# A change to a kernel

A Trainium2 kernel in raw Bass. Each change is traced through the code before it is run; then its result is given, and at the end why.

## The inputs

From the reference program:

~~~python
kernel_name = 'mk_gnn_resnorm_d4_gnn_r8_f93c7e'
~~~

The reference program's inputs, by name, type and shape:

~~~text
x: float32 [6250, 128]
src: int32 [106250]
dst: int32 [106250]
edge_type_40: int32 [106250]
L0_gnn_rFeatures: float32 [40, 128]
L0_gnn_relation_weights: float32 [40, 128, 128]
L0_gnn_loop_weight: float32 [128, 128]
L1_gnn_W: float32 [128, 256]
L1_gnn_att_src: float32 [4, 64]
L1_gnn_att_dst: float32 [4, 64]
L1_gnn_bias: float32 [256]
L1_gnn_fc_w: float32 [256, 128]
L1_gnn_fc_b: float32 [128]
L2_gnn_W_proj: float32 [128, 128]
L2_gnn_score_src: float32 [1, 4, 32]
L2_gnn_score_tgt: float32 [1, 4, 32]
L2_gnn_W_skip: float32 [128, 128]
L2_gnn_bias: float32 [128]
~~~

## The kernel

This version passes the check below. Parts that the changes do not touch are left out, as marked.

~~~python
import concourse.bass as bass
from concourse import mybir
from contextlib import ExitStack
fp32 = mybir.dt.float32
bf16 = mybir.dt.bfloat16
i32 = mybir.dt.int32
u8 = mybir.dt.uint8
ALU = mybir.AluOpType
ACT = mybir.ActivationFunctionType
AX = mybir.AxisListType
DVE_ENGINE = [mybir.EngineType.DVE]
PE_ENGINE = [mybir.EngineType.PE]
P = 128
D = 128
N = 6250
E = 106250
R = 40
HEADS = 4
F1 = 64
F2 = 32
CAPS, CD = 8, 16
ROUTINGS = 6
NT = -(-N // P)
NTP = NT + 1
NP = NTP * P
LAST = N - (NT - 1) * P
EJ = -(-E // P)
ELAST = E - (P - 1) * EJ
SU = 16
EJP = -(-EJ // SU) * SU
NCH = -(-(EJ + NT) // 16) * 16
CQ = 4
NQ = NCH // CQ
RING = 4
SLOTS = P * NCH
NPAIR = -(-((EJ + NT - 1 + NT) // 2) // 16) * 16
# ... lines 37 to 42 stand in the diff
            tiles.load(k + tiles.offset, 1)
        for off, fn in stages:
            if 0 <= k + off < count:
                fn(k + off, (k + off) % RING)
    first, last = 2, (count - 4) // RING
    for k in range(-4, first * RING):
        peeled(k)
    def turn(i):
        if tiles is not None:
            tiles.load(i * RING + tiles.offset, RING)
        for s in range(RING):
            for off, fn in stages:
                fn(i * RING + (s + off), (s + off) % RING)
    if straight:
        for i in range(first, last):
            turn(i)
    else:
        with eng.Fori(first, last) as i:
            turn(i)
    for k in range(last * RING, count + 4):
        peeled(k)
def gnn_resnorm_kernel(nc, x_in, src_in, dst_in, type_in, rfeat, relw, loopw,
                       w1, att_s, att_d, bias1, fcw, fcb,
                       wproj, sc_s, sc_t, wskip, bias2, out):
    ctx = ExitStack()
    with ctx:
        def sb(name, shape, dt, where=ctx):
            return where.enter_context(nc.sbuf_tensor(name, shape, dt))
        def sem(name, where=None):
            if where is None:
                return ctx.enter_context(nc.semaphore(name))
            where.sems.append(nc.alloc_semaphore(name))
            return where.sems[-1]
        class Phase(ExitStack):
            def __init__(self):
                super().__init__()
                self.sems = []
            def __exit__(self, *exc):
                if self.sems and exc[0] is None:
                    nc.clear_and_free_semaphores(self.sems)
                    nc.all_engine_barrier()
                return super().__exit__(*exc)
        s_tick = sem("waits_taken")
        ps = ctx.enter_context(nc.psum_tensor("ps", [P, 8, 512], fp32))
# ... lines 87 to 102 left out
        pair_tile = sb("pair_tile", [1, NPAIR], i32)
        pair_at = sb("pair_at", [1, NPAIR], i32)
        pair_ok = sb("pair_ok", [P, NPAIR, 2], fp32)
# ... lines 106 to 108 left out
        with Phase() as ph:
# ... lines 110 to 113 left out
            GRP = R * D // 512
            WRAP = 2
            UN = 4
# ... lines 117 to 152 left out
            pair_past = sb("pair_past", [NT, NPAIR + 1], fp32, ph)
            odd_past = sb("odd_past", [P, NPAIR + 1], fp32, ph)
            pair_tmp = sb("pair_tmp", [1, NPAIR], fp32, ph)
# ... lines 156 to 199 left out
            with nc.Block() as block:
                @block.sync
                def _(sp):
# ... lines 203 to 223 left out
                    flat = rfeat.rearrange("r d -> (r d)").unsqueeze(0)
                    sp.dma_start(rf_b[:, 0:R * D], flat.broadcast_to([P, R * D])).then_inc(s_w, 16)
                    sp.dma_start(rf_b[:, R * D:], flat[:, 0:WRAP * 512].broadcast_to([P, WRAP * 512])).then_inc(s_w, 16)
                    sp.wait_ge(s_w, 48)
                    for m in range(GROUPS):
                        sp.wait_ge(s_yc, m + 1)
                        for t, col, at, width in pieces(m):
                            sp.dma_start(y_view[t:t + 1, :, col:col + width].rearrange("t p w -> (t p) w"),
                                         y_out[:, m % YS, at:at + width]).then_inc(s_yo[m % YS], 16)
# ... lines 233 to 255 left out
                def _(dve):
                    v = nc.vector
                    n = [0]
                    def link(ins):
                        n[0] += 1
                        ins.then_inc(s_v, 1)
                        dve.wait_ge(s_v, n[0])
# ... lines 263 to 288 left out
                    link(v.scalar_tensor_tensor(out=tmp_f[:], in0=rank[:], scalar=float(R),
                                                in1=tmp_f[:], op0=ALU.mult, op1=ALU.add))
# ... lines 291 to 301 left out
                    link(v.tensor_tensor_scan(ends[:], onesf[:, 0:NT], nch_f[:], 0.0, ALU.mult, ALU.add))
                    link(v.tensor_tensor(run[:], ends[:], nch_f[:], ALU.subtract))
                    link(v.tensor_scalar(run[:], run[:], float(P), -1.0, ALU.mult, ALU.add))
                    link(v.tensor_tensor(base[:], ps[:, 6, 64:64 + NT], run[:], ALU.add))
                    v.nop().then_inc(s_base, 1)
                    def scan(t, a, b, out):
                        v.tensor_tensor_scan(out, one.broadcast_to([P, b - a]), eq[:, t, a:b], base[:, t:t + 1],
                                             ALU.mult, ALU.add).then_inc(s_scan, 1)
# ... lines 310 to 314 left out
                    def rows(a, b):
# ... lines 316 to 321 left out
                        link(v.scalar_tensor_tensor(out=rank[:, w], in0=tmp_f[:, w], scalar=float(NCH),
                                                    in1=rank[:, w], op0=ALU.mult, op1=ALU.add))
                        link(v.tensor_scalar(tmp_f[:, w], tile_b[:, w], float(NT), None, ALU.is_ge))
                        link(v.scalar_tensor_tensor(out=tmp_f[:, w], in0=own_row[:, w], scalar=float(SLOTS),
                                                    in1=tmp_f[:, w], op0=ALU.add, op1=ALU.mult))
# ... lines 327 to 371 left out
                    link(v.scalar_tensor_tensor(out=odd[:], in0=npr_f[:], scalar=2.0, in1=nch_f[:],
                                                op0=ALU.mult, op1=ALU.subtract))
                    v.tensor_tensor_scan(pair_ends[:], onesf[:, 0:NT], npr_f[:], 0.0, ALU.mult, ALU.add)\
# ... lines 375 to 378 left out
                    v.tensor_scalar(pair_past[:], chunk_no[:, 0:NPAIR + 1], pair_col[:, 0:1], None, ALU.is_ge)\
                     .then_inc(s_pp, 1)
                    dve.wait_ge(s_pt, 1)
                    link(v.tensor_copy(pair_tile[:], ps[0:1, 7, 0:NPAIR]))
                    link(v.tensor_copy(odd_past[:], ps[:, 0, 0:NPAIR + 1]))
                    v.nop().then_inc(s_free, 1)
                    link(v.scalar_tensor_tensor(out=pair_tmp[:], in0=chunk_no[0:1, 0:NPAIR], scalar=2.0,
                                                in1=odd_past[0:1, 0:NPAIR], op0=ALU.mult, op1=ALU.subtract))
                    link(v.tensor_scalar(pair_at[:], pair_tmp[:], float(NCH - 2), None, ALU.min))
                    link(v.memset(pair_ok[:], 1.0))
                    link(v.scalar_tensor_tensor(out=pair_ok[:, :, 1], in0=odd_past[:, 0:NPAIR], scalar=1.0,
                                                in1=odd_past[:, 1:NPAIR + 1], op0=ALU.add, op1=ALU.subtract))
                    dve.wait_ge(s_w, 48)
                    for m in range(GROUPS):
# ... lines 393 to 395 left out
                        at = UN * m % GRP * 512
                        v.tensor_tensor(y_out[:, m % YS, :],
                                        ps[:, m % 2 * UN:m % 2 * UN + UN, :].rearrange("p a w -> p (a w)"),
                                        rf_b[:, at:at + UN * 512], ALU.add).then_inc(s_yc, 1)
                @block.scalar
                def _(act):
                    for t in range(NA):
# ... lines 403 to 405 left out
                        nc.scalar.activation(junk[:], eq[:, t, :], ACT.Copy, accum_out=cnt[:, t:t + 1])\
                          .then_inc(s_cnt_a, 1)
                    for m in range(XG):
                        a, b = 4 * m, min(4 * m + 4, NTP)
                        act.wait_ge(s_xtp, m + 1)
                        nc.scalar.activation(x_t[:, a * P:b * P], ps[:, 6 + m % 2, 0:(b - a) * P], ACT.Copy)\
                          .then_inc(s_xt, 1)
                @block.tensor
                def _(pe):
# ... lines 415 to 444 left out
                    nc.tensor.matmul(ps[0:1, 7, 0:NPAIR], onesf[0:NT, 0:1], pair_past[:, 0:NPAIR],
                                     start=True, stop=True)
                    nc.tensor.matmul(ps[:, 0, 0:NPAIR + 1], odd_rows[:], pair_past[:], start=True, stop=True)\
# ... lines 448 to 513 left out
        class Tiles:
# ... lines 515 to 522 left out
            def __getitem__(self, at):
                s, c = at
                return self.regs[((s - self.offset) % RING) * CQ + c] if self.quads > 1 else self.regs[c]
        class TilesAhead:
# ... lines 527 to 537 left out
            def __getitem__(self, at):
                q, c = at
# ... lines 540 to 549 left out
        def normalizer(name, ph):
# ... lines 551 to 558 left out
            def dve_part(dve, link):
                v = nc.vector
                link(v.tensor_reduce(mean[:], x_sb[:], AX.X, ALU.add))
                link(v.tensor_scalar(mean[:], mean[:], 1.0 / D, None, ALU.mult))
# ... lines 563 to 566 left out
                v.tensor_scalar(var[:], var[:], 1.0 / D, 1e-5, ALU.mult, ALU.add).then_inc(s_var, 1)
                dve.wait_ge(s_std, 1)
                link(v.reciprocal(std[:], std[:]))
                link(v.tensor_tensor(x_sb[:], x_sb[:], std[:].unsqueeze(2).broadcast_to([P, NTP, D]), ALU.mult))
# ... lines 571 to 578 left out
            def link(ins):
                count[0] += 1
                ins.then_inc(s, 1)
                dve.wait_ge(s, base + count[0])
# ... lines 583 to 676 left out
        def dense_layer(name, ph, first, k, f, fc_in, fc_b, h_b, w_in, s_in, d_in, skip_in, skip_b,
# ... lines 678 to 730 left out
            with nc.Block() as block:
# ... lines 732 to 757 left out
                def _(dve):
                    v = nc.vector
                    link = linker(dve, s_l)
                    if first:
# ... lines 762 to 765 left out
                        link(v.reciprocal(den[:], den[:]))
                    else:
                        link(v.reciprocal(den[:], acc[:, :, k * D:k * D + HEADS]))
                    for a, b in PIECES:
                        if first:
                            v.tensor_tensor(feats[:, a:b, :], acc[:, a:b, 0:D],
                                            den[:, a:b, :].broadcast_to([P, b - a, D]), ALU.mult).then_inc(s_h, 1)
                        else:
                            v.tensor_tensor(feats[:, a:b, :].rearrange("p t (h f) -> p t h f", h=HEADS),
                                            acc[:, a:b, 0:k * D].rearrange("p t (h f) -> p t h f", h=HEADS),
                                            den[:, a:b, :].unsqueeze(3).broadcast_to([P, b - a, HEADS, k * D // HEADS]),
                                            ALU.mult).then_inc(s_h, 1)
# ... lines 778 to 781 left out
                    link(v.tensor_tensor(attw[:], att[:], wts[:, 0:hf].unsqueeze(1).broadcast_to([P, 2, hf]), ALU.mult))
# ... lines 783 to 793 left out
                    def centre(p):
# ... lines 795 to 797 left out
                        link(v.tensor_scalar(mean[:, a:b], mean[:, a:b], 1.0 / D, None, ALU.mult))
# ... lines 799 to 801 left out
                    def variance(p):
# ... lines 803 to 805 left out
                        v.tensor_scalar(var[:, a:b], var[:, a:b], 1.0 / D, 1e-5, ALU.mult, ALU.add).then_inc(s_var, 1)
                    def scale(p):
                        a, b = PIECES[p]
                        dve.wait_ge(s_std, p + 1)
                        link(v.reciprocal(std[:, a:b], std[:, a:b]))
                        dve.wait_ge(s_cen, p + 1)
                        v.tensor_tensor(x_sb[:, a:b, :], x_sb[:, a:b, :],
                                        std[:, a:b].unsqueeze(2).broadcast_to([P, b - a, D]), ALU.mult)\
# ... lines 814 to 864 left out
                def _(act):
                    def turned(g):
# ... lines 867 to 870 left out
                        for n in range(k):
                            out_ap = st_a[:, g % 2, n, 0:(b - a) * P]
                            in_ap = ps[:, turn_a[g % 2 * k + n], 0:(b - a) * P]
                            if first:
                                nc.scalar.activation(out_ap, in_ap, ACT.Copy).then_inc(s_sa, 1)
# ... lines 876 to 885 left out
                    def x_turned(g):
# ... lines 887 to 890 left out
                        nc.scalar.activation(st_b[:, g % 2, 0:(b - a) * P], ps[:, turn_b[g % 2], 0:(b - a) * P], ACT.Copy)\
# ... lines 892 to 970 left out
        def source_maximum(name, f, t_tab, keep_tab, most):
# ... lines 972 to 974 left out
            with Phase() as ph:
# ... lines 976 to 999 left out
                with nc.Block() as block:
# ... lines 1001 to 1026 left out
                    def _(dve):
# ... lines 1028 to 1039 left out
                        v.tensor_scalar(far[:], ident[:].unsqueeze(1).broadcast_to([P, HEADS, P]), -BIG, None,
                                        ALU.mult).then_inc(s_ini, 1)
# ... lines 1042 to 1064 left out
                    def _(act):
                        def pack(q, s):
# ... lines 1067 to 1069 left out
                            nc.scalar.activation(parts[:, s, :].rearrange("p (c w) -> p c w", w=HP),
                                                 ring[:, s].bitcast(bf16)[:, :, 2 * W:2 * RW], ACT.Copy)\
                              .then_inc(s_pack, 1)
                        def line(q, s):
# ... lines 1074 to 1076 left out
                            nc.scalar.activation(lines[:, s, :], turned(s), ACT.Copy).then_inc(s_line, 1)
# ... lines 1078 to 1101 left out
        def target_rows(name, ph, a_src, a_dst, most, exp_n, own):
# ... lines 1103 to 1107 left out
            with nc.Block() as block:
                @block.vector
                def _(dve):
# ... lines 1111 to 1115 left out
                    link(v.scalar_tensor_tensor(out=own[:], in0=own[:], scalar=0.2, in1=own[:],
                                                op0=ALU.mult, op1=ALU.max))
                    link(v.tensor_tensor(most[:], most[:], a_dst[:], ALU.add))
                    m = both[:, :, HEADS:2 * HEADS]
                    link(v.scalar_tensor_tensor(out=m, in0=most[:], scalar=0.2, in1=most[:],
                                                op0=ALU.mult, op1=ALU.max))
# ... lines 1122 to 1124 left out
                def _(act):
                    act.wait_ge(s_m, 1)
                    nc.scalar.activation(own[:], own[:], ACT.Exp).then_inc(s_g, 1)
        def attend_pairs(name, f, t_tab, keep_tab, exp_n, own):
# ... lines 1129 to 1132 left out
            NO = NPAIR // OP
            OC = 2 * OP
            ZR, HR, WR, MS = 4, 8, 2, 3
            HB_AHEAD = 2
            with Phase() as ph:
# ... lines 1138 to 1143 left out
                most_ok = sb(f"caps_{name}", [P, 2 * NPAIR], fp32, ph)
# ... lines 1145 to 1152 left out
                s_e = sem(f"exponentials_{name}", ph)
# ... lines 1154 to 1164 left out
                def hot_bytes(g, at):
                    return hb[:, g % HR].rearrange("p a c w -> p (a c) w")[:, :, at:at + P]
# ... lines 1167 to 1170 left out
                def score_of(g):
                    at = OC * 2 * HEADS
                    return ps[:, 6 + g % 2, at:at + OC * HEADS].rearrange("p (c h) -> p c h", h=HEADS)
                with nc.Block() as block:
# ... lines 1175 to 1202 left out
                    def _(pool):
                        for g in range(NO):
                            pool.wait_ge(s_e, g + 1)
                            if g >= MS:
                                pool.wait_ge(s_sum, (g - MS + 1) * OP)
                            nc.gpsimd.tensor_tensor(
                                msg[:, g % MS, :, 0:hf].rearrange("p c (h f) -> p c h f", f=f),
                                rows_of(g)[:, :, 0:hf].rearrange("p c (h f) -> p c h f", f=f),
                                msg[:, g % MS, :, hf:W].unsqueeze(3).broadcast_to([P, OC, HEADS, f]), ALU.mult)\
                              .then_inc(s_msg, 1)
                    @block.vector
                    def _(dve):
                        v = nc.vector
                        v.tensor_scalar(most_ok[:], pair_ok[:].rearrange("p a c -> p (a c)"), -1.0, BIG,
                                        ALU.add, ALU.mult).then_inc(s_ini, 1)
                        dve.wait_ge(s_ini, 1)
                        def sent(g):
                            dve.wait_ge(s_exp, g + 1)
                            if g >= 2:
                                dve.wait_ge(s_e, g - 1)
# ... lines 1223 to 1230 left out
                        def score_low(g):
                            dve.wait_ge(s_s, 6 * g + 2)
                            v.tensor_scalar(low[:, g % 2], score_of(g), 0.2, None, ALU.mult).then_inc(s_s, 1)
# ... lines 1234 to 1244 left out
                        def begin():
                            dve.wait_ge(s_own, 16)
                            a = acc[:, :, 0:hf].rearrange("p t (h f) -> p t h f", f=f)
                            v.tensor_tensor(a, a, own[:].unsqueeze(3).broadcast_to([P, NTP, HEADS, f]), ALU.mult)\
# ... lines 1249 to 1283 left out
                        dve.wait_ge(s_acc, NPAIR)
                    @block.scalar
                    def _(act):
                        def widen(g):
# ... lines 1288 to 1290 left out
                            nc.scalar.activation(wide[:, g % WR], hot_bytes(g, 0), ACT.Copy).then_inc(s_wide, 1)
                        def exponential(g):
# ... lines 1293 to 1295 left out
                            nc.scalar.activation(msg[:, g % MS, :, hf:W], score_of(g), ACT.Exp).then_inc(s_e, 1)
                        def hot(g):
                            if g >= WR:
                                act.wait_ge(s_sum, (g - 1) * OP)
                            nc.scalar.activation(hots[:, g % WR], hot_bytes(g, P), ACT.Copy).then_inc(s_hot, 1)
# ... lines 1301 to 1338 left out
        def attend_batches(name, f, t_tab, a_dst, last_neg, top_neg):
# ... lines 1340 to 1342 left out
            BC = 16
            NB = NCH // BC
            ZR, HR, WR, NR = 3, 3, 2, 4
            GROUPS = ((0, 3), (3, 6), (6, 9), (9, 12), (12, 14), (14, 16))
            NG = len(GROUPS)
            with Phase() as ph:
# ... lines 1349 to 1377 left out
                s_e = sem(f"exponentials_{name}", ph)
# ... lines 1379 to 1382 left out
                def sums(c):
                    bank, at = (c // 3, c % 3) if c < 12 else (4 + (c - 12) // 2, c % 2)
                    return ps[:, bank, at * W:(at + 1) * W]
# ... lines 1386 to 1397 left out
                with nc.Block() as block:
# ... lines 1399 to 1416 left out
                    def _(dve):
# ... lines 1418 to 1426 left out
                        def scores(b):
# ... lines 1428 to 1435 left out
                            if b >= WR:
                                dve.wait_ge(s_e, b - WR + 1)
                            v.tensor_scalar(low[:, b % WR], sent, 0.2, None, ALU.mult).then_inc(s_sc, 1)
# ... lines 1439 to 1450 left out
                        def messages(b):
                            dve.wait_ge(s_f, b + 1)
                            for c0 in range(0, BC, BC // 2):
                                c = slice(c0, c0 + BC // 2)
                                v.tensor_tensor(
# ... lines 1456 to 1458 left out
                                    .broadcast_to([P, BC // 2, HEADS, f]), ALU.mult)\
                                 .then_inc(s_m, 1)
                        tiles = TilesAhead(DVE_ENGINE)
                        def add(b, n):
                            dve.wait_ge(s_sum, NG * b + n + 1)
                            s = b % NR
                            for c in range(*GROUPS[n]):
                                at = b * BC + c
                                tile = tiles[at // CQ, at % CQ]
                                a = acc[:, bass.ds(tile, 1), 0:W].rearrange("p t w -> p (t w)")
                                if at:
                                    dve.wait_ge(s_acc, at)
                                if c == 0:
                                    v.scalar_tensor_tensor(out=a, in0=a, scalar=fade[:, s:s + 1], in1=sums(c),
                                                           op0=ALU.mult, op1=ALU.add).then_inc(s_acc, 1)
                                else:
                                    v.tensor_tensor(a, sums(c), a, ALU.add).then_inc(s_acc, 1)
                                if at:
                                    dve.wait_ge(s_last, at)
# ... lines 1478 to 1494 left out
                        at = (NB - 1) % NR
                        v.tensor_copy(top_neg[:], neg[:, at:at + 1]).then_inc(s_l, 1)
                    @block.scalar
                    def _(act):
                        def widen(b):
# ... lines 1500 to 1502 left out
                            nc.scalar.activation(wide[:, b % WR], hb[:, b % HR, :, 0:P], ACT.Copy).then_inc(s_wide, 1)
                        def shift(b):
                            s, before = b % NR, (b - 1) % NR
                            act.wait_ge(s_bc, b + 1)
                            nc.scalar.activation(neg[:, s:s + 1], spread(b), ACT.Copy, scale=-1.0).then_inc(s_neg, 1)
                            act.wait_ge(s_neg, b + 1)
                            nc.scalar.activation(fade[:, s:s + 1], neg[:, before:before + 1], ACT.Exp,
# ... lines 1510 to 1512 left out
                            nc.scalar.activation(factors(b).rearrange("p (c h) -> p c h", h=HEADS), low[:, b % WR], ACT.Exp,
                                                 bias=neg[:, s:s + 1]).then_inc(s_f, 1)
                            nc.scalar.activation(msg[:, b % WR, :, hf:W], low[:, b % WR], ACT.Exp,
                                                 bias=neg[:, s:s + 1]).then_inc(s_e, 1)
                        def hot(b):
                            if b >= WR:
                                act.wait_ge(s_sum, NG * (b - WR + 1))
                            nc.scalar.activation(hots[:, b % WR], hb[:, b % HR, :, P:2 * P], ACT.Copy).then_inc(s_hot, 1)
# ... lines 1521 to 1528 left out
                    def _(pe):
                        tiles = TilesAhead(PE_ENGINE)
                        pe.wait_ge(s_ini, 1)
                        def expand(b):
# ... lines 1533 to 1536 left out
                            for c in range(BC):
                                at = b * BC + c
                                last = nc.tensor.matmul(
                                    expanded(b)[:, c * HW:(c + 1) * HW], wide[:, b % WR, c, :],
                                    exp_n[:, bass.ds(tiles[at // CQ, at % CQ], 1), :, :].rearrange("p t k w -> p (t k w)"),
# ... lines 1542 to 1550 left out
                        def totals(b):
                            pe.wait_ge(s_hot, b + 1)
                            for n, (c0, c1) in enumerate(GROUPS):
                                if c0 == 0:
                                    pe.wait_ge(s_e, b + 1)
# ... lines 1556 to 1598 left out
        with Phase() as l2:
# ... lines 1600 to 1607 left out
            with Phase() as ph:
# ... lines 1609 to 1614 left out
                with nc.Block() as block:
                    @block.vector
                    def _(dve):
# ... lines 1618 to 1621 left out
                        link(v.tensor_tensor(den[:], acc[:, :, D:D + HEADS], rf, ALU.mult))
                        link(v.tensor_scalar(den[:], den[:], 1e-16, None, ALU.add))
                        link(v.reciprocal(den[:], den[:]))
                        link(v.tensor_tensor(den[:], den[:], rf, ALU.mult))
                        a = acc[:, :, 0:D]
                        link(v.tensor_tensor(a.rearrange("p t (h f) -> p t h f", f=F2),
                                             a.rearrange("p t (h f) -> p t h f", f=F2),
                                             den[:].unsqueeze(3).broadcast_to([P, NTP, HEADS, F2]), ALU.mult))
# ... lines 1630 to 1637 left out
                    def _(act):
                        nc.scalar.activation(last_neg[:], last_neg[:], ACT.Exp, bias=top_neg[:, 0:1], scale=-1.0)\
                          .then_inc(s_rf, 1)
                        act.wait_ge(s_low, 1)
                        nc.scalar.activation(low[:], low[:], ACT.Exp).then_inc(s_ex, 1)
# ... lines 1643 to 1645 left out
        with Phase() as l3:
# ... lines 1647 to 1650 left out
            nrm = sb("nrm", [P, NTP * CAPS], fp32, l3)
            def capsule_norm(dve, link, src, dst, s_from, s_to, base):
# ... lines 1653 to 1658 left out
                link(v.reciprocal(nrm[:], nrm[:]))
                link(v.tensor_tensor(dst[:].rearrange("p t (k c) -> p (t k) c", c=CD),
                                     src[:].rearrange("p t (k c) -> p (t k) c", c=CD),
                                     nrm[:].unsqueeze(2).broadcast_to([P, NTP * CAPS, CD]), ALU.mult))
# ... lines 1663 to 1685 left out
            def first_round(name):
                OC = 8
                NO = NCH // OC
                ZR, WR = 5, 2
                with Phase() as ph:
# ... lines 1691 to 1695 left out
                    prod = sb(f"prod_{name}", [P, OC * CAPS, CD], fp32, ph)
                    dot = sb(f"dot_{name}", [P, 2, OC * CAPS], fp32, ph)
                    ex = sb(f"ex_{name}", [P, 2, OC * CAPS], fp32, ph)
                    share = sb(f"share_{name}", [P, 2, OC * CAPS], fp32, ph)
                    tot = sb(f"tot_{name}", [P, 2, OC], fp32, ph)
# ... lines 1701 to 1708 left out
                    s_dot = sem(f"dots_{name}", ph)
                    s_e = sem(f"exponentials_{name}", ph)
                    s_p = sem(f"inverses_{name}", ph)
# ... lines 1712 to 1723 left out
                    with nc.Block() as block:
# ... lines 1725 to 1754 left out
                        def _(dve):
                            v = nc.vector
                            tiles = TilesAhead(DVE_ENGINE)
                            def product(g):
                                dve.wait_ge(s_z[g % ZR], rows_gathered(g))
                                dve.wait_ge(s_exp, g + 1)
                                if g >= 1:
                                    dve.wait_ge(s_dot, g)
                                up = ps[:, 2 * (g % 2):2 * (g % 2) + 2, :].rearrange("p b (c d) -> p (b c) d", d=D)
                                v.tensor_tensor(prod[:].rearrange("p (c k) d -> p c (k d)", k=CAPS), up, z[:, g % ZR],
                                                ALU.mult).then_inc(s_prod, 1)
                            def reduce(g):
                                dve.wait_ge(s_prod, g + 1)
                                if g >= 2:
                                    dve.wait_ge(s_e, g - 1)
                                v.tensor_reduce(dot[:, g % 2, :], prod[:], AX.X, ALU.add).then_inc(s_dot, 1)
                            def total_share(g):
                                dve.wait_ge(s_e, g + 1)
                                v.tensor_reduce(tot[:, g % 2, :], ex[:, g % 2, :].rearrange("p (c k) -> p c k", k=CAPS),
                                                AX.X, ALU.add).then_inc(s_p, 1)
                            def share_inverse(g):
                                dve.wait_ge(s_p, 2 * g + 1)
                                v.reciprocal(tot[:, g % 2, :], tot[:, g % 2, :]).then_inc(s_p, 1)
                            def shares(g):
                                dve.wait_ge(s_p, 2 * g + 2)
                                if g >= 2:
                                    dve.wait_ge(s_msg, g - 1)
                                v.tensor_tensor(share[:, g % 2, :].rearrange("p (c k) -> p c k", k=CAPS),
                                                ex[:, g % 2, :].rearrange("p (c k) -> p c k", k=CAPS),
                                                tot[:, g % 2, :].unsqueeze(2).broadcast_to([P, OC, CAPS]), ALU.mult)\
                                 .then_inc(s_share, 1)
                            def message(g):
# ... lines 1787 to 1789 left out
                                v.tensor_tensor(
                                    msg[:, g % WR].rearrange("p c (k d) -> p c k d", d=CD),
                                    z[:, g % ZR].rearrange("p c (k d) -> p c k d", d=CD),
                                    share[:, g % 2, :].rearrange("p (c k) -> p c k", k=CAPS).unsqueeze(3)
                                    .broadcast_to([P, OC, CAPS, CD]), ALU.mult).then_inc(s_msg, 1)
                            def add(g, c):
                                if c == 0:
                                    dve.wait_ge(s_sum, g + 1)
                                at = g * OC + c
                                if at:
                                    dve.wait_ge(s_acc, at)
                                t = u_sum[:, bass.ds(tiles[at // CQ, at % CQ], 1), :].rearrange("p t w -> p (t w)")
# ... lines 1802 to 1837 left out
                        def _(act):
                            for begun in u_sums:
                                nc.scalar.activation(begun[:], unit[:], ACT.Copy).then_inc(s_u, 1)
                            def widen(g):
# ... lines 1842 to 1844 left out
                                nc.scalar.activation(wide[:, g % WR], hb[:, g % ZR, :, 0:P], ACT.Copy).then_inc(s_wide, 1)
                            def exponential(g):
                                act.wait_ge(s_dot, g + 1)
                                if g >= 2:
                                    act.wait_ge(s_share, g - 1)
                                nc.scalar.activation(ex[:, g % 2, :], dot[:, g % 2, :], ACT.Exp).then_inc(s_e, 1)
                            def hot(g):
                                if g >= WR:
                                    act.wait_ge(s_sum, g - WR + 1)
                                nc.scalar.activation(hots[:, g % WR], hb[:, g % ZR, :, P:2 * P], ACT.Copy).then_inc(s_hot, 1)
# ... lines 1855 to 1865 left out
                        @block.tensor
                        def _(pe):
                            tiles = TilesAhead(PE_ENGINE)
                            def expand(g):
                                pe.wait_ge(s_wide, g + 1)
                                if g >= 2:
                                    pe.wait_ge(s_prod, g - 1)
                                for c in range(OC):
                                    at = g * OC + c
                                    last = nc.tensor.matmul(
                                        ps[:, 2 * (g % 2) + c // 4, c % 4 * D:(c % 4 + 1) * D], wide[:, g % WR, c, :],
                                        unit[:, bass.ds(tiles[at // CQ, at % CQ], 1), :].rearrange("p t w -> p (t w)"),
                                        start=True, stop=True)
                                last.then_inc(s_exp, 1)
                            def total(g):
                                pe.wait_ge(s_msg, g + 1)
                                pe.wait_ge(s_hot, g + 1)
                                if g >= 2:
                                    pe.wait_ge(s_acc, (g - 1) * OC)
                                for c in range(OC):
                                    last = nc.tensor.matmul(
                                        ps[:, 4 + 2 * (g % 2) + c // 4, c % 4 * D:(c % 4 + 1) * D], hots[:, g % WR, c, :],
                                        msg[:, g % WR, c, :], start=True, stop=True)
                                last.then_inc(s_sum, 1)
                            for k in range(-2, NO):
                                if k + 2 < NO:
                                    expand(k + 2)
                                    if k % 2 and (k + 3) * OC < NCH:
                                        tiles.load((k + 3) // 2)
                                if k >= 0:
                                    total(k)
            def later_rounds(name, rounds):
                OP = 4
                NO = NPAIR // OP
                OC = 2 * OP
                ZR, WR = 6, 2
                parts = [(0, 13), (13, 26), (26, 38), (38, NTP)]
                with Phase() as ph:
                    zo = sb(f"zo_{name}", [P, ZR, OP, 2, ZW], fp32, ph)
                    wide = sb(f"wide_{name}", [P, WR, OC, P], fp32, ph)
                    hots = sb(f"hots_{name}", [P, WR, OC, P], fp32, ph)
# ... lines 1907 to 1913 stand in the diff
                    s_ok = sem(f"pair_flags_{name}", ph)
                    s_wide = sem(f"hot_widened_{name}", ph)
                    s_hot = sem(f"hot_{name}", ph)
                    s_exp = sem(f"u_expanded_{name}", ph)
                    s_prod = sem(f"products_{name}", ph)
                    s_half = sem(f"half_sums_{name}", ph)
                    s_dot = sem(f"dots_{name}", ph)
                    s_e = sem(f"exponentials_{name}", ph)
                    s_p = sem(f"inverses_{name}", ph)
                    s_share = sem(f"shares_{name}", ph)
                    s_msg = sem(f"messages_{name}", ph)
                    s_sum = sem(f"summed_{name}", ph)
                    s_acc = sem(f"added_{name}", ph)
                    s_l = sem(f"arithmetic_{name}", ph)
                    s_sq = sem(f"squares_{name}", ph)
                    s_ss = sem(f"square_sums_{name}", ph)
                    s_rt = sem(f"roots_{name}", ph)
                    s_go = sem(f"round_ready_{name}", ph)
                    s_u = sem(f"sums_begun_{name}", ph)
                    flat = ps[:, 6:8, :].rearrange("p b w -> p (b w)")
                    RESETS = 10
                    def inverse(g):
                        at = 2 * NPAIR + g % 2 * OC
                        return flat[:, at:at + OC]
                    def loaded_pairs(g):
                        return (g // ZR + 1) * (OP * 16)
                    def z_of(g):
                        return zo[:, g % ZR, :, :, 0:D].rearrange("p a c w -> p (a c) w")
                    def hot_bytes(g, turned):
                        b = zo[:, g % ZR].rearrange("p a c w -> p (a c) w").bitcast(u8)
                        at = 4 * D + (0 if turned else P)
                        return b[:, :, at:at + P]
                    def sums_of(r):
                        return u_sums[(r + 1) % 2]
                    def norms(a, b):
                        return nrm[:, a * CAPS:b * CAPS]
                    def capsules(big, a, b):
                        return big[:, a:b, :].rearrange("p t (k c) -> p (t k) c", c=CD)
                    def registers(engine, table, o, most):
                        return nc.values_load_multi_w_load_instructions(
                            table[0:1, o * OP:min(o + 4, NO) * OP], engines=engine, min_val=0, max_val=most,
                            skip_runtime_bounds_check_because="a bucket or a chunk number, bounded where the table is made")[1]
                    with nc.Block() as block:
                        @block.sync
                        def _(sp):
                            for g in range(rounds * NO):
                                o = g % NO
                                if o % 4 == 0:
                                    places = registers([mybir.EngineType.SP], pair_at, o, NCH - 2)
                                if g >= ZR:
                                    sp.wait_ge(s_msg, g - ZR + 1)
                                    sp.wait_ge(s_hot, g - ZR + 1)
                                for a in range(OP):
                                    sp.dma_start(zo[:, g % ZR, a],
                                                 zo_tab[:, bass.ds(places[o % 4 * OP + a], 2), :])\
                                      .then_inc(s_z[g % ZR], 16)
                        @block.gpsimd
                        def _(pool):
                            def message(g):
                                pool.wait_ge(s_share, g + 1)
                                if g >= WR:
                                    pool.wait_ge(s_sum, g - 1)
                                nc.gpsimd.tensor_tensor(
                                    msg[:, g % WR].rearrange("p c (k d) -> p c k d", d=CD),
                                    z_of(g).rearrange("p c (k d) -> p c k d", d=CD),
                                    share[:, g % 2, :].rearrange("p (c k) -> p c k", k=CAPS).unsqueeze(3)
                                    .broadcast_to([P, OC, CAPS, CD]), ALU.mult).then_inc(s_msg, 1)
                            def fold(g):
                                pool.wait_ge(s_prod, g + 1)
                                nc.gpsimd.tensor_tensor(prod[:, :, 0:CD // 2], prod[:, :, 0:CD // 2],
                                                        prod[:, :, CD // 2:CD], ALU.add).then_inc(s_half, 1)
                            for r in range(rounds):
                                for k in range(-1, NO + 1):
                                    if k >= 1:
                                        message(r * NO + k - 1)
                                    if k + 1 < NO:
                                        fold(r * NO + k + 1)
                        @block.vector
                        def _(dve):
# ... lines 1993 to 2000 stand in the diff
                                if g >= 1:
                                    dve.wait_ge(s_dot, g)
                                up = ps[:, 2 * (g % 2):2 * (g % 2) + 2, :].rearrange("p b (c d) -> p (b c) d", d=D)
                                v.tensor_tensor(prod[:].rearrange("p (c k) d -> p c (k d)", k=CAPS), up, z_of(g),
                                                ALU.mult).then_inc(s_prod, 1)
                            def reduce(g):
                                dve.wait_ge(s_half, g + 1)
                                if g >= 2:
                                    dve.wait_ge(s_e, g - 1)
# ... lines 2010 to 2032 stand in the diff
                                    dve.wait_ge(s_sum, g + 1)
                                if g or a:
                                    dve.wait_ge(s_acc, g * OP + a)
                                t = sums_of(r)[:, bass.ds(tiles[g % NO % 4 * OP + a], 1), :].rearrange("p t w -> p (t w)")
                                v.tensor_tensor(t, ps[:, 4 + g % 2, a * D:(a + 1) * D], t, ALU.add)\
                                 .then_inc(s_acc, 1)
                            for r in range(rounds):
                                for k in range(-1, NO + 2):
                                    g, late = r * NO + k, r * NO + k - 2
                                    now, behind = 0 <= k < NO, k >= 2
                                    if behind and (k - 2) % 4 == 0:
                                        tiles = next_tiles
                                    if now:
                                        reduce(g)
                                    if r >= 1 and k == 2:
                                        dve.wait_ge(s_u, r * RESETS)
                                    if behind:
                                        add(r, late, 0)
                                    if k + 1 < NO:
                                        product(g + 1)
                                    if 0 <= k - 1 < NO and (k - 1) % 4 == 0:
                                        next_tiles = registers(DVE_ENGINE, pair_tile, k - 1, NT)
                                    if behind:
                                        add(r, late, 1)
                                    if now:
                                        total_share(g)
                                    if behind:
                                        add(r, late, 2)
                                    if now:
                                        share_inverse(g)
# ... lines 2063 to 2069 stand in the diff
                                    dve.wait_ge(s_sq, 4 * r + n + 1)
                                    v.tensor_reduce(norms(a, b), capsules(u, a, b), AX.X, ALU.add).then_inc(s_ss, 1)
                                for n, (a, b) in enumerate([(parts[0][0], parts[1][1]), (parts[2][0], parts[3][1])]):
                                    dve.wait_ge(s_rt, 2 * r + n + 1)
                                    link(v.tensor_scalar(norms(a, b), norms(a, b), 1e-12, None, ALU.max))
                                    link(v.reciprocal(norms(a, b), norms(a, b)))
                                    v.tensor_tensor(capsules(u, a, b), capsules(sums_of(r), a, b),
                                                    norms(a, b).unsqueeze(2).broadcast_to([P, (b - a) * CAPS, CD]),
                                                    ALU.mult).then_inc(s_go, 1)
                            dve.wait_ge(s_go, 2 * rounds)
                        @block.scalar
                        def _(act):
                            def widen(g):
                                act.wait_ge(s_z[g % ZR], loaded_pairs(g))
                                if g >= WR:
                                    act.wait_ge(s_exp, g - 1)
# ... lines 2086 to 2095 stand in the diff
                                nc.scalar.activation(hots[:, g % WR], hot_bytes(g, False), ACT.Copy).then_inc(s_hot, 1)
                            def reset(r, n):
# ... lines 2098 to 2103 stand in the diff
                                if r >= 1:
                                    act.wait_ge(s_go, 2 * r)
                                widen(r * NO + 2)
                                for k in range(NO):
                                    g = r * NO + k
                                    exponential(g)
                                    if k + 3 < NO or (k + 3 < NO + 2 and r + 1 < rounds):
                                        widen(g + 3)
                                    hot(g)
                                    if 4 <= k < 4 + RESETS and r + 1 < rounds:
                                        reset(r, k - 4)
                                act.wait_ge(s_acc, (r + 1) * NPAIR)
                                for a, b in parts:
                                    nc.scalar.activation(u[:, a:b, :], sums_of(r)[:, a:b, :], ACT.Square).then_inc(s_sq, 1)
                                for n, (a, b) in enumerate([(parts[0][0], parts[1][1]), (parts[2][0], parts[3][1])]):
                                    act.wait_ge(s_ss, 4 * r + 2 * n + 2)
                                    nc.scalar.activation(norms(a, b), norms(a, b), ACT.Sqrt).then_inc(s_rt, 1)
                        @block.tensor
                        def _(pe):
                            def expand(g, tiles):
                                pe.wait_ge(s_wide, g + 1)
                                if g >= 2:
                                    pe.wait_ge(s_prod, g - 1)
                                for c in range(OC):
                                    last = nc.tensor.matmul(
                                        ps[:, 2 * (g % 2) + c // 4, c % 4 * D:(c % 4 + 1) * D], wide[:, g % WR, c, :],
                                        u[:, bass.ds(tiles[g % NO % 4 * OP + c // 2], 1), :].rearrange("p t w -> p (t w)"),
                                        start=True, stop=True)
                                last.then_inc(s_exp, 1)
                            def total(g):
                                pe.wait_ge(s_msg, g + 1)
                                pe.wait_ge(s_hot, g + 1)
                                if g >= 2:
                                    pe.wait_ge(s_acc, (g - 1) * OP)
                                for c in range(OC):
                                    last = nc.tensor.matmul(
                                        ps[:, 4 + g % 2, c // 2 * D:(c // 2 + 1) * D], hots[:, g % WR, c, :],
                                        msg[:, g % WR, c, :], start=c % 2 == 0, stop=c % 2 == 1)
                                last.then_inc(s_sum, 1)
                            for r in range(rounds):
                                if r >= 1:
# ... lines 2145 to 2195 left out
~~~

## The check

Each version is built for the chip and then run in the instruction-level simulator with its race detector on. The run must end, and the outputs must be finite and agree with the reference within bounds. A version can fail by a data race, a semaphore race, a deadlock, NaN or inf, wrong values, a read of memory that it has not written, or a refusal by the build. The simulator fills memory that was never written with NaN and refuses most reads of bytes that still belong to an earlier tile. The race detector takes semaphore waits and drains, with what follows from them, as order. Queue order serves between TensorE's matmuls and transposes, except in the row-tile case below; on another engine it does not order a compute instruction's write after an earlier compute instruction's read, whatever the distance. It also counts as data races, when nothing orders them, two engines on one PSUM bank and 32-partition quadrant, reads included; two matmuls from different row tiles of one tiling mode into one bank and quadrant; and two Pool instructions in which different Q7 cores both read or both write the same 16 partitions, the cores being counted from each operand's start partition. A wait on an engine's compute instruction covers its earlier compute instructions. Most reads of SBUF or PSUM bytes last written under another tensor's name are refused, padding included.

## Change 1, to the kernel above

~~~diff
--- before.py
+++ after.py
@@ -37,6 +37,7 @@
 ZW = D + 2 * P // 4
 SPLIT_W = 3 * HEADS // 2
 BIG = 1e30
+HUGE = 3e38
 def sweep(eng, stages, tiles=None, count=NQ, straight=False):
     def peeled(k):
         if tiles is not None and 0 <= k + tiles.offset < count:
@@ -1907,7 +1908,7 @@
                     msg = sb(f"msg_{name}", [P, WR, OC, D], fp32, ph)
                     prod = sb(f"prod_{name}", [P, OC * CAPS, CD], fp32, ph)
                     dot = sb(f"dot_{name}", [P, 2, OC * CAPS], fp32, ph)
-                    ex = sb(f"ex_{name}", [P, 2, OC * CAPS], fp32, ph)
+                    ex = sb(f"ex_{name}", [P, 2, OC, CAPS + 1], fp32, ph)
                     share = sb(f"share_{name}", [P, 2, OC * CAPS], fp32, ph)
                     tot = sb(f"tot_{name}", [P, 2, OC], fp32, ph)
                     s_z = [sem(f"pairs_in_{name}_{s}", ph) for s in range(ZR)]
@@ -1993,8 +1994,7 @@
                             v = nc.vector
                             link = linker(dve, s_l)
                             ok = pair_ok[:].rearrange("p a c -> p (a c)")
-                            link(v.tensor_copy(flat[:, 0:512], ok[:, 0:512]))
-                            link(v.tensor_copy(flat[:, 512:2 * NPAIR], ok[:, 512:2 * NPAIR]))
+                            v.tensor_scalar(ok, ok, -HUGE, HUGE, ALU.mult, ALU.add).then_inc(s_ok, 1)
                             def product(g):
                                 dve.wait_ge(s_z[g % ZR], loaded_pairs(g))
                                 dve.wait_ge(s_exp, g + 1)
@@ -2010,23 +2010,18 @@
                                 v.tensor_reduce(dot[:, g % 2, :], prod[:, :, 0:CD // 2], AX.X, ALU.add).then_inc(s_dot, 1)
                             def total_share(g):
                                 dve.wait_ge(s_e, g + 1)
-                                v.tensor_reduce(tot[:, g % 2, :], ex[:, g % 2, :].rearrange("p (c k) -> p c k", k=CAPS),
+                                v.tensor_reduce(tot[:, g % 2, :], ex[:, g % 2],
                                                 AX.X, ALU.add).then_inc(s_p, 1)
                             def share_inverse(g):
-                                dve.wait_ge(s_p, 3 * g + 1)
-                                v.reciprocal(tot[:, g % 2, :], tot[:, g % 2, :]).then_inc(s_p, 1)
-                            def flagged(g):
-                                dve.wait_ge(s_p, 3 * g + 2)
-                                at = g % NO * OC
-                                v.tensor_tensor(inverse(g), flat[:, at:at + OC], tot[:, g % 2, :], ALU.mult)\
-                                 .then_inc(s_p, 1)
+                                dve.wait_ge(s_p, 2 * g + 1)
+                                v.reciprocal(inverse(g), tot[:, g % 2, :]).then_inc(s_p, 1)
                             def shares(g):
-                                dve.wait_ge(s_p, 3 * g + 3)
+                                dve.wait_ge(s_p, 2 * g + 2)
                                 if g >= 2:
                                     dve.wait_ge(s_msg, g - 1)
                                 v.tensor_tensor(share[:, g % 2, :].rearrange("p (c k) -> p c k", k=CAPS),
                                                 inverse(g).unsqueeze(2).broadcast_to([P, OC, CAPS]),
-                                                ex[:, g % 2, :].rearrange("p (c k) -> p c k", k=CAPS), ALU.mult)\
+                                                ex[:, g % 2, :, 0:CAPS], ALU.mult)\
                                  .then_inc(s_share, 1)
                             def add(r, g, a):
                                 if a == 0:
@@ -2063,7 +2058,6 @@
                                     if behind:
                                         add(r, late, 3)
                                     if now:
-                                        flagged(g)
                                         shares(g)
                                 dve.wait_ge(s_acc, (r + 1) * NPAIR)
                                 for n, (a, b) in enumerate(parts):
@@ -2086,10 +2080,15 @@
                                 nc.scalar.activation(wide[:, g % WR], hot_bytes(g, True), ACT.Copy)\
                                   .then_inc(s_wide, 1)
                             def exponential(g):
-                                act.wait_ge(s_dot, g + 1)
                                 if g >= 2:
                                     act.wait_ge(s_share, g - 1)
-                                nc.scalar.activation(ex[:, g % 2, :], dot[:, g % 2, :], ACT.Exp).then_inc(s_e, 1)
+                                at = g % NO * OC
+                                nc.scalar.activation(ex[:, g % 2, :, CAPS], pair_ok[:].rearrange("p a c -> p (a c)")[:, at:at + OC],
+                                                     ACT.Copy)
+                                act.wait_ge(s_dot, g + 1)
+                                nc.scalar.activation(ex[:, g % 2, :, 0:CAPS],
+                                                     dot[:, g % 2, :].rearrange("p (c k) -> p c k", k=CAPS), ACT.Exp)\
+                                  .then_inc(s_e, 1)
                             def hot(g):
                                 if g >= WR:
                                     act.wait_ge(s_sum, g - 1)
@@ -2098,6 +2097,7 @@
                                 a, b = n * NTP // RESETS, (n + 1) * NTP // RESETS
                                 nc.scalar.activation(sums_of(r - 1)[:, a:b, :], unit[:, a:b, :], ACT.Copy)\
                                   .then_inc(s_u, 1)
+                            act.wait_ge(s_ok, 1)
                             widen(0)
                             widen(1)
                             for r in range(rounds):
~~~

### Trace

1. The diff, hunk by hunk.
- Hunk 1: adds `HUGE = 3e38`.
- Hunk 2: `ex` in `later_rounds` grows from `[P, 2, OC * CAPS]` to `[P, 2, OC, CAPS + 1]`, that is 128 to 144 fp32 a partition.
- Hunk 3: removes two linked copies of `ok` into `flat` (PSUM banks 6 and 7); adds an in-place `tensor_scalar` on `pair_ok` that increments `s_ok`.
- Hunk 4: `total_share` reduces over 9 columns; `share_inverse` writes `inverse(g)` in PSUM; `flagged` goes; `s_p` counts 2 a group instead of 3; `shares` reads `ex[..., 0:CAPS]`.
- Hunk 5: drops the call `flagged(g)`.
- Hunk 6: `exponential` gains a ScalarE Copy from `pair_ok` into column 8 of `ex`; the `s_dot` wait moves below it; Exp writes columns 0 to 7.
- Hunk 7: `act.wait_ge(s_ok, 1)` before `widen(0)`.

2. Sizes. NT = 49, EJ = 831, NPAIR = ceil(464 / 16) * 16 = 464, with (831 + 48 + 49) // 2 = 464. NO = 116, OC = 8. `ok` has 928 columns. `inverse(g)` is `flat[:, 928:936]` or `flat[:, 936:944]`, inside 1024 columns, so in bank 7. The Copy reads `at = g % NO * OC`: 0 for g = 0, 8 for g = 1, 920 for g = 115, ending at 928. All in bounds. SBUF grows by 64 bytes a partition.

3. Values. `pair_ok` is memset to 1.0, and column 1 becomes `odd_past[k] + 1 - odd_past[k+1]`. The removed `flagged` used it as a multiplier, so 1 keeps a chunk and 0 drops it. The new form `ok * -3e38 + 3e38` gives 0 for 1 and 3e38 for 0. The value 3e38 lies below the fp32 maximum of about 3.4e38. For a kept chunk the ninth column is 0 and the total is unchanged. For a dropped chunk the total is 3e38 plus eight exponentials; `capsule_norm` and the end-of-round scaling normalise capsules, so these are small and cannot overflow the sum. The reciprocal is about 3.3e-39, a subnormal or zero, and the share is negligible against the old exact 0. No inf arises.

4. Is `pair_ok` read after being overwritten in place? The rewrite stands outside `for r in range(rounds)`, so it runs once a call. A second call would map 3e38 to -inf. `later_rounds(name, rounds)` carries the rounds inside itself, with `sums_of(r)` alternating and `r + 1 < rounds` lookahead, so the printed structure covers all later rounds in one call; the call site is left out. The other printed reader, `most_ok` in `attend_pairs`, belongs to the attention layers, whose `Phase` exit ends in `nc.all_engine_barrier()`, and the capsule phase `l3` follows `l2` in the code. On the printed lines the rewrite has no later reader that expects 0 or 1.

5. `s_ok`. Declared in the unchanged line `s_ok = sem(f"pair_flags_{name}", ph)`. No printed line of the old block used it. It now has one increment, on the `tensor_scalar` itself, and one wait for 1 on ScalarE before any `exponential`. The Copy's read of `pair_ok` therefore follows the write, and a single increment leaves the wait unambiguous. VectorE issues that instruction first with no wait, so no cycle can form here.

6. The unsignalled Copy: is its write ordered before the readers? It carries no `then_inc`, but the following Exp increments `s_e`, and `total_share` has `dve.wait_ge(s_e, g + 1)`. The check takes a wait on an engine's compute instruction to cover its earlier compute instructions, so for g = 0 the wait for 1 covers Copy(0). `shares` reads only columns 0 to 7.

7. Copy(g) against the earlier read of the slot. Column 8 of slot g % 2 was read by `total_share(g - 2)`. Copy(g) stands behind `act.wait_ge(s_share, g - 1)`: for g = 2 this is `shares(0)`, which waited `s_p >= 2`, after `total_share(0)`. For g = 116 the wait is 115, `shares(114)`, the same slot 0. For g = 0 and 1 no earlier reader exists in the phase. The earlier write Copy(g - 2) is covered through `s_e`, `s_p` and `s_share`.

8. Copy(g) against Exp(g), neighbours on ScalarE. Copy writes element 8 of each 9-wide row, Exp writes elements 0 to 7. The bytes interleave and none is shared. Together they fill all 72 elements that the reduce reads, so nothing unwritten is read. Exp still stands behind the `s_dot` wait, and `reduce` still waits `s_e >= g - 1` before reusing `dot`. The neighbour before, `hot` or `reset` or `widen`, touches other tensors.

9. `s_p` counts. Each group now has two increments: `total_share(g)` makes 2g + 1, `share_inverse(g)` makes 2g + 2. g = 0 waits 1 then 2; g = 1 waits 3 then 4; g = 115 waits 231 then 232; g = 116 continues at 233, since g = r * NO + k. Could a wait be met by another increment? Both incrementers of a group are issued before the waits for them, and those of g + 1 only after `shares(g)` passed its wait for 2g + 2. Each value has one source.

10. Slot reuse on VectorE. `total_share(g)` writes `tot` slot g % 2, last read by `share_inverse(g - 2)`; VectorE waited for 2(g - 2) + 2 in `shares(g - 2)`, which closes it. `share_inverse(g)` writes `inverse(g)`, last read by `shares(g - 2)`. The chain: `total_share(g)` waited `s_e >= g + 1`, Exp(g) followed `s_share >= g - 1`, and `share_inverse(g)` waits on `total_share(g)`. The write comes after the read.

11. PSUM legality and banks. The reciprocal reads SBUF and writes fp32 to PSUM; the Trainium skill, "PSUM — Partial Sum Buffer", allows VectorE writes of 4-byte dtypes and at most one PSUM tensor input. `shares` has one, `inverse(g)`. TensorE here writes banks 0 to 3 in `expand` and 4, 5 in `total`; ScalarE touches no PSUM in the printed block. Bank 7 has VectorE alone. `inverse(g)` is written in this phase before its first read. The Trainium skill, "ScalarE: Activation LUTs", notes that copy is in every table set, so Copy beside Exp needs no other set.

12. Removed waits. The two `link` copies took their `s_l` increments and waits with them; `linker` counts its own calls, so the later links shift together. No printed line waits on `s_l` from another engine. Those copies guarded only `flat[:, 0:928]`, which nothing reads now. The wait of `flagged` is replaced by the wait for 2g + 2 in `shares`.

13. Progress. Copy(g) needs only `shares(g - 2)`, a wait ScalarE already had before Exp(g). Swapping the order of the two waits adds no dependency, so the schedule that ended before still ends.

14. Forecast. No printed line leads to a fault. The riskiest new access is the unsignalled Copy into `ex[:, g % 2, :, CAPS]`, closed behind by `act.wait_ge(s_share, g - 1)` and ahead by `dve.wait_ge(s_e, g + 1)`. The remaining exposure is the in-place rewrite of `pair_ok`, whose call site is left out. The version is expected to pass.

Verdict before the run: it passes the check (chance of passing: 82 in 100).

### Result

The version passed the check. It also gave the right result on a Trainium2 chip.

## Why change 1 passed

A near version failed with a data race:

~~~text
PsumBankConflict: PSUM bank conflict (core 0): DVE WRITE(ps) and the earlier Activation READ(ps) both use PSUM bank 7, partitions 0-31, and nothing orders them: the earlier instruction is Activation instruction #1858 and engine DVE is only synchronized with Activation instructions through #1855.
Prior Instruction I-172272 : ACT Activation wait:S[shares_r2]>=63 out=[dt.float32@ex_r2_set+8:[[144, 128], [9, 8]]] in=[dt.float32@ps_set+3584:[[4096, 128], [1, 8]], 0, 1, 0] func=ActivationFunctionType.Copy 
[cut]
~~~

From that version to this one:

~~~diff
--- before.py
+++ after.py
@@ -1995,6 +1995,5 @@
                             link = linker(dve, s_l)
                             ok = pair_ok[:].rearrange("p a c -> p (a c)")
-                            for a, b in ((0, 512), (512, 2 * NPAIR)):
-                                v.tensor_scalar(flat[:, a:b], ok[:, a:b], -HUGE, HUGE, ALU.mult, ALU.add).then_inc(s_ok, 1)
+                            v.tensor_scalar(ok, ok, -HUGE, HUGE, ALU.mult, ALU.add).then_inc(s_ok, 1)
                             def product(g):
                                 dve.wait_ge(s_z[g % ZR], loaded_pairs(g))
@@ -2085,5 +2084,6 @@
                                     act.wait_ge(s_share, g - 1)
                                 at = g % NO * OC
-                                nc.scalar.activation(ex[:, g % 2, :, CAPS], flat[:, at:at + OC], ACT.Copy)
+                                nc.scalar.activation(ex[:, g % 2, :, CAPS], pair_ok[:].rearrange("p a c -> p (a c)")[:, at:at + OC],
+                                                     ACT.Copy)
                                 act.wait_ge(s_dot, g + 1)
                                 nc.scalar.activation(ex[:, g % 2, :, 0:CAPS],
@@ -2098,5 +2098,5 @@
                                 nc.scalar.activation(sums_of(r - 1)[:, a:b, :], unit[:, a:b, :], ACT.Copy)\
                                   .then_inc(s_u, 1)
-                            act.wait_ge(s_ok, 2)
+                            act.wait_ge(s_ok, 1)
                             widen(0)
                             widen(1)
~~~

The most fragile place is the operand of ScalarE's new Copy. It reads `pair_ok[:].rearrange("p a c -> p (a c)")[:, at:at + OC]`, which is SBUF. Bank 7, where `share_inverse` writes `inverse(g)` at columns 928 to 943 of `flat`, therefore stays with VectorE alone.

The near version wrote the flags into `flat` and had ScalarE read `flat[:, at:at + OC]`. That read enters bank 7 at `at` = 512, g = 64. The message matches: `ps_set+3584` is 7 × 512, and `shares_r2>=63` is the wait for g - 1.

Copy(64) waits only for `shares(62)`. The VectorE write is cut from the message; it is likely `share_inverse(63)`, ordered only after Exp(63) through `s_e`. That fits #1855 against #1858, with `widen` and `hot` between them.

The columns are disjoint, 512 to 519 against 936 to 943. The rule comes from the message and from the Trainium skill, "PSUM — Partial Sum Buffer", which agree: two engines on one bank and quadrant collide even at different addresses, and the hardware raises an error. A chip run of the near version: not run.

The original kernel also kept the flags in `flat`, but only VectorE's `flagged` read them.

The trace in hindsight. Step 11 decided it: ScalarE touches no PSUM in this block, so bank 7 has one engine. Step 14 ranked the unsignalled Copy's write into `ex` as riskiest, while the near version shows the sharper risk lay in where that Copy reads. Step 4 rested on the left-out call site of `later_rounds`. Step 3 inferred both the 0 or 1 values of `pair_ok` and the small exponentials from partly printed code. The correct outputs, in the simulator and on the chip, settle these doubts for the tested inputs: the in-place rewrite did no harm, and the 3e38 column produced no inf or NaN in the result.

To carry over. When a change moves the read of a table to another engine, check whether the table lies in PSUM, and run the index over the whole loop to see whether it enters a bank that another engine uses without an ordering wait. Disjoint columns of one bank and quadrant give no protection, and here the overlap began only at g = 64.
